# A change to a kernel

A Trainium2 kernel in raw Bass for eight cores. Each change is traced through the code before it is run; then its result is given, and at the end why.

## The inputs

From the reference program:

~~~python
kernel_name = 'mk_seq_preln_d1_jaxref_1024_f81518'
def setup_inputs(seed: int = 0):
    np.random.seed(seed)
    _w = jnp.asarray
    def _L0_attn_setup():
        import jax, jax.numpy as jnp
        import numpy as np
        EPS = 1e-08
        key = jax.random.key(seed)
        k0, k1, k2, k3 = jax.random.split(key, 4)
        B, S, D = (8, 2048, 1024)
        scale = 1.0 / np.sqrt(D)
        x = jax.random.normal(k0, (B, S, D), dtype=jnp.float32)
        Wq = jax.random.normal(k1, (D, D), dtype=jnp.float32) * scale
        Wk = jax.random.normal(k2, (D, D), dtype=jnp.float32) * scale
        Wv = jax.random.normal(k3, (D, D), dtype=jnp.float32) * scale
        return {'x': x, 'Wq': Wq, 'Wk': Wk, 'Wv': Wv}
    _L0_attn_in = _L0_attn_setup()
    def _L0_ffn_setup():
        import jax, jax.numpy as jnp
        import numpy as np
        BLOCK = 16
        _GRID = jnp.array([0.0, 0.5, 1.0, 1.5, 2.0, 3.0, 4.0, 6.0], dtype=jnp.float32)
        _MID = jnp.array([0.25, 0.75, 1.25, 1.75, 2.5, 3.5, 5.0], dtype=jnp.float32)
        def fp4_quant_dequant(x):
            shape = x.shape
            xb = x.reshape(shape[:-1] + (shape[-1] // BLOCK, BLOCK))
            scale = jnp.max(jnp.abs(xb), axis=-1, keepdims=True) / 6.0
            scale = jnp.maximum(scale, jnp.float32(1e-12))
            xn = xb / scale
            idx = jnp.searchsorted(_MID, jnp.abs(xn))
            q = _GRID[idx] * jnp.sign(xn) * scale
            return q.reshape(shape)
        def fp4_linear(x, w):
            xq = fp4_quant_dequant(x)
            wq = fp4_quant_dequant(w)
            return jnp.einsum('bsk,nk->bsn', xq, wq)
        key = jax.random.key(seed)
        k1, k2, k3, k4 = jax.random.split(key, 4)
        H, I = (1024, 2816)
        x = jax.random.normal(k1, (4, 4096, H), dtype=jnp.float32)
        w_gate = jax.random.normal(k2, (I, H), dtype=jnp.float32) * 0.02
        w_up = jax.random.normal(k3, (I, H), dtype=jnp.float32) * 0.02
        w_down = jax.random.normal(k4, (H, I), dtype=jnp.float32) * 0.02
        return {'x': x, 'w_gate': w_gate, 'w_up': w_up, 'w_down': w_down}
    _L0_ffn_in = _L0_ffn_setup()
    _d = {
        "L0_attn_x": _L0_attn_in["x"],
        "L0_attn_Wq": _L0_attn_in["Wq"],
        "L0_attn_Wk": _L0_attn_in["Wk"],
        "L0_attn_Wv": _L0_attn_in["Wv"],
        "L0_ffn_w_gate": _L0_ffn_in["w_gate"],
        "L0_ffn_w_up": _L0_ffn_in["w_up"],
        "L0_ffn_w_down": _L0_ffn_in["w_down"],
    }
    _x0 = _d["L0_attn_x"]
    _d["L0_attn_x"] = jax.random.normal(jax.random.fold_in(jax.random.key(seed), 1), (32, 2048, 1024), dtype=_x0.dtype)
    del _x0
    return _d
~~~

## The kernel

This version passes the check below. Parts that the changes do not touch are left out, as marked.

~~~python
import numpy as np
import ml_dtypes
import contextlib
import concourse.bass as bass
import concourse.mybir as mybir
from concourse.bass_utils import run_bass_kernel_spmd
dt = mybir.dt
F32, F16, I16 = dt.float32, dt.float16, dt.int16
ALU = mybir.AluOpType
ACT = mybir.ActivationFunctionType
AX = mybir.AxisListType
D = 1024
DFF = 2816
NCORES = 8
_c = np.float64(np.pi) / 512.0
PI_HI = float(np.float32(_c))
PI_LO = float(np.float32(_c - np.float64(np.float32(_c))))
SCALE_UP = 16384.0
ACT_CONSTS = [1e-8]
INV_N2 = 2.0 / 1024.0
_CONST_CACHE = {}
def host_consts():
    if _CONST_CACHE:
        return _CONST_CACHE
    e = np.arange(512, dtype=np.int64)
    f = np.concatenate([np.arange(0, 512, 2), np.arange(1, 512, 2)]).astype(np.int64)
    fc = np.concatenate([f, [512]])
    mc = ((256 - np.outer(e, fc) + 512) % 1024) - 512
    ms = ((-np.outer(e, f[1:]) + 512) % 1024) - 512
    mc[mc == -512] = 0
    ms[ms == -512] = 0
    MF = np.concatenate([mc, ms], axis=1).astype(np.int16)
    t = np.arange(128)
    U = ((t[:, None] <= t[None, :]) * (2.0 / 1024.0)).astype(np.float16)
    _CONST_CACHE.update(MF=MF, U=U, IDENT=np.eye(128, dtype=np.float16))
    return _CONST_CACHE
def build(nb, seq):
    NT = nb * (seq // 128)
    NCH = seq // 128
    rows = nb * seq
    nc = bass.Bass("TRN2", target_bir_lowering=False)
    h_x = nc.dram_tensor("x", [rows, D], F32, kind="ExternalInput").ap()
    h_wq = nc.dram_tensor("wq", [D, D], F32, kind="ExternalInput").ap()
    h_wk = nc.dram_tensor("wk", [D, D], F32, kind="ExternalInput").ap()
    h_wv = nc.dram_tensor("wv", [D, D], F32, kind="ExternalInput").ap()
    h_wg = nc.dram_tensor("wg", [DFF, D], F32, kind="ExternalInput").ap()
    h_wu = nc.dram_tensor("wu", [DFF, D], F32, kind="ExternalInput").ap()
    h_wd = nc.dram_tensor("wd", [D, DFF], F32, kind="ExternalInput").ap()
    h_mf = nc.dram_tensor("mf", [D // 2, D], I16, kind="ExternalInput").ap()
    h_u = nc.dram_tensor("u", [128, 128], F16, kind="ExternalInput").ap()
    h_id = nc.dram_tensor("ident", [128, 128], F16, kind="ExternalInput").ap()
    h_out = nc.dram_tensor("out", [rows, D], F32, kind="ExternalOutput").ap()
    h_x2 = nc.dram_tensor("x2spill", [rows, D], F32, kind="Internal").ap()
    h_wuT = nc.dram_tensor("wuT", [128, 8 * DFF], F16, kind="Internal").ap()
    h_wdT = nc.dram_tensor("wdT", [128, 22 * D], F16, kind="Internal").ap()
    es = contextlib.ExitStack()
    SB = lambda n, s, d=F32: es.enter_context(nc.sbuf_tensor(n, s, d))
    SEM = lambda n: es.enter_context(nc.semaphore(n))
    cpool = SB("cpool", [128, len(ACT_CONSTS)])
    for i, v in enumerate(ACT_CONSTS):
        nc.const_aps.register(F32, v, cpool[:, i:i + 1])
    u16 = SB("u16", [128, 128], F16)
    r16 = SB("r16", [128, 128], F16)
    id16 = SB("id16", [128, 128], F16)
    mhalf = SB("mhalf", [128, 1])
    NXA = 7
    NQ = 2
    lsum = [SB(f"lsum_{r}", [128, 1]) for r in range(2)]
    lneg = [SB(f"lneg_{r}", [128, 1]) for r in range(2)]
    lsq = [SB(f"lsq_{r}", [128, 1]) for r in range(2)]
    vtmp = SB("vtmp", [128, 1])
    rsn = SB("rsn", [128, 1])
    nmn = SB("nmn", [128, NXA])
    rp1 = SB("rp1", [128, NXA])
    qbm = SB("qbm", [128, 64])
    qinv = SB("qinv", [128, 64])
    qsd = [SB(f"qsd_{r}", [128, 64]) for r in range(2)]
    st2 = [SB(f"st2_{r}", [128, 12]) for r in range(2)]
    mv2 = [SB(f"mv2_{r}", [128, 2]) for r in range(2)]
    ve2 = [SB(f"ve2_{r}", [128, 1]) for r in range(2)]
    rs2 = [SB(f"rs2_{r}", [128, 1]) for r in range(2)]
    nm2 = [SB(f"nm2_{r}", [128, 1]) for r in range(2)]
    xbm = SB("xbm", [128, 64])
    xsd = SB("xsd", [128, 64])
    xiv = SB("xiv", [128, 64])
    hbm, hsd, hiv = qbm, qsd[0], qinv
    P0, P1, PSD = [es.enter_context(nc.psum_tensor(n, [128, D], F32)) for n in ("ps0", "ps1", "psd")]
    PST = [es.enter_context(nc.psum_tensor(f"pst{i}", [128, D], F16)) for i in range(2)]
    with contextlib.ExitStack() as scope1:
        S1 = lambda n, s, d=F32: scope1.enter_context(nc.sbuf_tensor(n, s, d))
        F16b = S1("f16b", [128, 4 * D], F16)
        We = [S1("we_0", [128, 4 * D], F16)]
        Wo = [S1("wo_0", [128, 4 * D], F16)]
        wf = [S1(f"wf_{i}", [128, 2, D]) for i in range(2)]
        qnp = S1("qnp", [128, D], F16)
    WgT = SB("wgT", [128, 8 * DFF], F16)
    with contextlib.ExitStack() as scopeA:
        SA = lambda n, s, d=F32: scopeA.enter_context(nc.sbuf_tensor(n, s, d))
        G16 = {k: SA(f"g16_{k}", [128, 8 * D], F16) for k in "kqv"}
        A16 = SA("a16", [128, 8 * 512], F16)
        with contextlib.ExitStack() as scopeW:
            wf.append(scopeW.enter_context(nc.sbuf_tensor("wf_2", [128, 2, D], F32)))
        x_last = SA(f"x_{NXA - 1}", [128, D])
        xpad = SA("xpad", [128, D])
        x_sb = [SA(f"x_{i}", [128, D]) for i in range(NXA - 1)] + [x_last]
        xln = [SA(f"xln_{r}", [128, D], F16) for r in range(2)]
        xlnT = [SA(f"xlnT_{r}", [128, 8, 128], F16) for r in range(2)]
        fkq = [SA(f"fkq_{r}", [128, 2, D], F16) for r in range(2)]
        qraw = [SA(f"qraw_{i}", [128, D]) for i in range(2)]
        qn = SA("qn", [128, D], F16)
        q16 = [SA(f"q16_{i}", [128, D], F16) for i in range(2)]
        qT = [SA(f"qT_{i}", [128, 8, 128], F16) for i in range(2)]
        with contextlib.ExitStack() as scopeP:
            SP_ = lambda n, s, d=F32: scopeP.enter_context(nc.sbuf_tensor(n, s, d))
            We.append(SP_("we_1", [128, 4 * D], F16))
            Wo.append(SP_("wo_1", [128, 4 * D], F16))
# ... lines 117 to 121 left out
        kq = [SA(f"kq_{r}", [128, 2, D], F16) for r in range(2)]
        z_s = [SA(f"z_{r}", [128, D], F16) for r in range(2)]
        zx = SA("zx", [128, D], F16)
        wx = SA("wx", [128, D], F16)
        w_s = [SA(f"w_{r}", [128, D], F16) for r in range(2)]
        wT = [SA(f"wT_{r}", [128, 8, 128], F16) for r in range(2)]
    SB2 = SB
    WuT = SB2("wuT_sb", [128, 8 * DFF], F16)
    WdT = SB2("wdT_sb", [128, 22 * D], F16)
    NX = 5
    xr = [SB2(f"xr_{i}", [128, D]) for i in range(1, NX)]
    xr = [SB2("xr_0", [128, D])] + xr
    xf = SB2("xf", [128, D])
    xn = SB2("xn", [128, D], F16)
    xq = [SB2(f"xq_{r}", [128, D], F16) for r in range(2)]
    xqT = [SB2(f"xqT_{r}", [128, 8, 128], F16) for r in range(2)]
    sil = [SB2(f"sil_{i}", [128, 512]) for i in range(3)]
    hf = [SB2(f"hf_{m}", [128, 1024]) for m in range(3)]
    hn = SB2("hn", [128, 1024], F16)
    hq = [SB2(f"hq_{m}", [128, 1024], F16) for m in range(2)]
    hqT = [SB2(f"hqT_{r}", [128, 22, 128], F16) for r in range(2)]
    JCH = [(o, min(512, DFF - o)) for o in range(0, DFF, 512)]
    SEC = [(0, 1024), (1024, 1024), (2048, 768)]
    NJ = len(JCH)
    jobs = [("u", i, 0, D) for i in range(22)] + [("g", i, 0, D) for i in range(22)]
    for i in range(8):
        for off in range(0, DFF, D):
            jobs.append(("d", i, off, min(D, DFF - off)))
    NW = len(jobs)
    h_wsrc = {"g": h_wg, "u": h_wu, "d": h_wd}
    NQST = [sum(1 for j in range(r, NW, 2) if jobs[j][0] != "g") for r in range(2)]
    NPRE = 8
    def jobs_of(i):
        if i < 0:
            return list(range(NPRE))
        return [NPRE + i] if NPRE + i < NW else []
    PRO = NT - 3
    assert NW - NPRE <= PRO - 1
    s_const, s_u, s_ang, s_sin = map(SEM, ("const", "u", "ang", "sin"))
    s_mf = [SEM(f"mf{i}") for i in range(4)]
    s_wf = [SEM(f"wf{i}") for i in range(3)]
    s_we, s_wo, s_gpe, s_g, s_r16 = map(SEM, ("we", "wo", "gpe", "g", "r16"))
    s_id, s_tr, s_te = map(SEM, ("idl", "tr", "te"))
    s_a = SEM("a")
    s_x = [SEM(f"xld{i}") for i in range(NXA)]
    s_st = [SEM(f"st{i}") for i in range(NXA)]
    s_ls, s_ln, s_lq, s_rs, s_xln = map(SEM, ("ls", "ln", "lq", "rs", "xln"))
    s_k, s_q, s_v, s_cu, s_cr, s_inv = map(SEM, ("k", "q", "v", "cu", "cr", "inv"))
    s_ek, s_eq, s_ev, s_sq, s_ua, s_ch = map(SEM, ("ek", "eq", "ev", "sq", "ua", "ch"))
    s_un, s_z, s_w, s_x2 = map(SEM, ("un", "z", "w", "x2"))
    s_qld = [SEM("qld0"), SEM("qld1")]
    s_qz = SEM("qz")
    s_qs = SEM("qs")
    s_qst = [SEM("qst0"), SEM("qst1")]
    s_wu = [SEM(f"wu{j}") for j in range(NJ)]
    s_wd = [SEM(f"wd{m}") for m in range(3)]
    s_xr = [SEM(f"xr{i}") for i in range(NX)]
    s_bn2, s_rs2, s_xf = map(SEM, ("bn2", "rs2", "xf"))
    s_xqz = SEM("xqz")
    s_gu, s_sil, s_h, s_hqz = map(SEM, ("gu", "sil", "h", "hqz"))
    s_dn, s_res = map(SEM, ("dn", "res"))
    s_out = [SEM(f"out{i}") for i in range(NX)]
    def b3(ap):
        return ap.rearrange("p (b k) -> p b k", k=16)
    def bc(ap, n):
        return ap.unsqueeze(2).broadcast_to((128, n, 16))
    def by_half(ap):
        return ap.rearrange("p (h g f) -> p g h f", h=2, g=2)
    def PSG(n):
        return (P0, P1, PSD)[n % 3]
    def jobs_k(i):
        return {0: [0, 1], 1: [5]}.get(i, [])
    def jobs_q(i):
        return {0: [2, 3], 1: [6]}.get(i, [])
    def jobs_v(i):
        return {0: [4], 1: [7]}.get(i, []) + (jobs_of(i - 1) if i >= 1 else [])
    def flips():
        yield from (("a", ec) for ec in range(4))
        yield from (("x", t) for t in range(2))
        for i in range(NT):
            yield from (("j", j) for j in jobs_k(i))
            if i >= 2:
                yield ("w", i - 2)
            yield from (("j", j) for j in jobs_q(i))
            if 1 <= i and i + 1 < NT:
                yield ("x", i + 1)
            yield from (("j", j) for j in jobs_v(i))
            if i == NT - 1:
                yield ("fx", 0)
        yield from (("w", NT - 2), ("w", NT - 1), ("fx", 1))
        for t in range(1, NT):
            if t == 1:
                yield from (("fh", 0, 0), ("fh", 0, 1))
# ... lines 215 to 222 left out
    TN = {key: n for n, key in enumerate(flips())}
    def made(key):
        return TN[key] + 1
    def flip(pe, key, src, nblk):
        n = TN[key]
        if n >= 2:
            pe.wait_ge(s_te, n - 1)
        for b in range(nblk):
            mm = pe.transpose(PST[n % 2][:, b * 128:(b + 1) * 128],
                              src[:, b * 128:(b + 1) * 128], id16[:])
        mm.then_inc(s_tr, 1)
    def unflip(s, key, dst, nblk):
        n = TN[key]
        s.wait_ge(s_tr, n + 1)
        s.copy(dst, PST[n % 2][:, 0:nblk * 128].rearrange("p (k n) -> p k n", k=nblk)).then_inc(s_te, 1)
    QZ, QM = 6, 4
    def qnb(j):
        return qnp if j < NPRE and j % 2 == 1 else qn
    def nst(j, r):
        return sum(1 for i in range(r, j, 2) if jobs[i][0] != "g")
    def quant_a(v, src, bm, sd, iv, dst, w, sem, base):
        nbk = w // 16
        v.tensor_reduce(bm[:, 0:nbk], b3(src), AX.X, ALU.max,
                        apply_absolute_value=True).then_inc(sem, 1)
        v.wait_ge(sem, base + 1)
        v.tensor_scalar(sd[:, 0:nbk], bm[:, 0:nbk], SCALE_UP / 6.0, SCALE_UP * 1e-12,
                        ALU.mult, ALU.max).then_inc(sem, 1)
        v.wait_ge(sem, base + 2)
        v.reciprocal(iv[:, 0:nbk], sd[:, 0:nbk]).then_inc(sem, 1)
        v.wait_ge(sem, base + 3)
        v.tensor_tensor(b3(dst), b3(src), bc(iv[:, 0:nbk], nbk), ALU.mult).then_inc(sem, 1)
    def quant_bits(v, n16, sem, base):
        bits = n16.bitcast(I16)
        v.wait_ge(sem, base + 4)
        v.tensor_scalar(bits, bits, 255.0, None, ALU.add).then_inc(sem, 1)
        v.wait_ge(sem, base + 5)
        v.tensor_scalar(bits, bits, -512, None, ALU.bitwise_and).then_inc(sem, 1)
    def quant_b(v, n16, sd, dst, w, sem, base):
        nbk = w // 16
        quant_bits(v, n16, sem, base)
        v.wait_ge(sem, base + 6)
        v.tensor_tensor(b3(dst), b3(n16), bc(sd[:, 0:nbk], nbk), ALU.mult).then_inc(sem, 1)
    def row(t):
        return t * 128
    def xrload(sp, t):
        if t >= NX:
            sp.wait_ge(s_out[t % NX], 16 * (t // NX))
        sp.wait_ge(s_st[t % NXA], 16 * (t // NXA + 1))
        sp.dma_start(xr[t % NX][:], h_x2[row(t):row(t) + 128, :]).then_inc(s_xr[t % NX], 16)
    def wu_load(g, j):
        o, w = JCH[j]
        g.dma_start(WuT[:, 8 * o:8 * (o + w)], h_wuT[:, 8 * o:8 * (o + w)]).then_inc(s_wu[j], 16)
    def wd_load(g):
        for m, (o, w) in enumerate(SEC):
            g0, g1 = o // 128, (o + w) // 128
            g.dma_start(WdT[:, g0 * D:g1 * D], h_wdT[:, g0 * D:g1 * D]).then_inc(s_wd[m], 16)
    def ffn_sync(sp):
        sp.wait_ge(s_un, 2 * NT)
        for t in range(3, NT):
            xrload(sp, t)
        for i in range(NX):
            n = len(range(i, NT, NX))
            if n:
                sp.wait_ge(s_out[i], 16 * n)
    def stats2(g, t):
        r = t % 2
        g.wait_ge(s_bn2, 3 * t + 3)
        if t >= 2:
            g.wait_ge(s_xf, t - 1)
        g.tensor_scalar(ve2[r][:], mv2[r][:, 1:2], 1e-5, None, ALU.add).then_inc(s_rs2, 1)
        g.wait_ge(s_rs2, 3 * t + 1)
        g.tensor_tensor(rs2[r][:], ve2[r][:], mhalf[:], ALU.pow).then_inc(s_rs2, 1)
        g.wait_ge(s_rs2, 3 * t + 2)
        g.tensor_scalar(nm2[r][:], mv2[r][:, 0:1], rs2[r][:], -1.0, ALU.mult,
                        ALU.mult).then_inc(s_rs2, 1)
    def xstore(g, t):
        g.wait_ge(s_x2, 3 * t + 3)
        g.dma_start(h_x2[row(t):row(t) + 128, :], x_sb[t % NXA][:]).then_inc(s_st[t % NXA], 16)
    def ffn_gpsimd(g):
        def store(t):
            g.wait_ge(s_res, t + 1)
            g.dma_start(h_out[row(t):row(t) + 128, :], xr[t % NX][:]).then_inc(s_out[t % NX], 16)
        xstore(g, NT - 1)
        g.wait_ge(s_inv, NT)
        for i in range(NXA):
            g.wait_ge(s_st[i], 16 * len(range(i, NT, NXA)))
        wd_load(g)
        for t in range(NT):
            if t >= 2:
                store(t - 2)
            if t + 2 < NT:
                stats2(g, t + 2)
        store(NT - 2)
        store(NT - 1)
    def xnorm(s, t):
        s.wait_ge(s_rs2, 3 * t + 3)
        if t >= 1:
            s.wait_ge(s_xqz, 7 * (t - 1) + 4)
        else:
            s.wait_ge(s_qs, NW)
        s.activation(xf[:], xr[t % NX][:], ACT.Identity, bias=nm2[t % 2][:],
                     scale=rs2[t % 2][:]).then_inc(s_xf, 1)
    def ev_fx(s, t):
        if t >= 2:
            s.wait_ge(s_gu, NJ * (t - 1))
        elif t == 0:
            for r in range(2):
                s.wait_ge(s_qst[r], 16 * NQST[r])
        unflip(s, ("fx", t), xqT[t % 2][:], 8)
    def ev_w(s, t):
        if t >= 2:
            s.wait_ge(s_inv, t - 1)
        unflip(s, ("w", t), wT[t % 2][:], 8)
    def ffn_scalar(s):
        def silu(t, j):
            o, w = JCH[j]
            n = NJ * t + j
            s.wait_ge(s_gu, n + 1)
            if n >= 3:
                s.wait_ge(s_h, n - 2)
            elif n >= 1:
                s.wait_ge(s_z, 4 * NT - 2)
            s.activation(sil[n % 3][:, 0:w], PSF(n)[:, 0:w], ACT.Silu).then_inc(s_sil, 1)
        def ev_h(t, m):
            o, w = SEC[m]
            if t >= 2:
                s.wait_ge(s_dn, t - 1)
            unflip(s, ("fh", t, m), hqT[t % 2][:, o // 128:(o + w) // 128, :], w // 128)
# ... lines 351 to 382 left out
    def xstats(v, t):
        r = t % 2
        v.wait_ge(s_xr[t % NX], 16 * (t // NX + 1))
        if t >= 2:
            v.wait_ge(s_rs2, 3 * (t - 1))
        v.bn_stats(st2[r][:, 0:6], xr[t % NX][:, 0:512]).then_inc(s_bn2, 1)
        v.bn_stats(st2[r][:, 6:12], xr[t % NX][:, 512:1024]).then_inc(s_bn2, 1)
        v.wait_ge(s_bn2, 3 * t + 2)
        v.bn_aggr(mv2[r][:], st2[r][:]).then_inc(s_bn2, 1)
    def xquant_a(v, t):
        v.wait_ge(s_xf, t + 1)
        if t >= 1:
            v.wait_ge(s_xqz, 7 * t)
        quant_a(v, xf[:], xbm, xsd, xiv, xn[:], D, s_xqz, 7 * t)
    def xquant_b(v, t):
        if t >= 2:
            v.wait_ge(s_tr, made(("fx", t - 2)))
        elif t == 0:
            v.wait_ge(s_te, made(("j", NW - 1)))
        quant_b(v, xn[:], xsd, xq[t % 2][:], D, s_xqz, 7 * t)
    def inv_dst(t):
        return PSD if t == NT - 1 else P1
    def x2(v, t):
        i = t % NXA
        ev, od = inv_dst(t)[:, 0:512], inv_dst(t)[:, 512:1024]
        x = x_sb[i]
        x3 = x[:].rearrange("p (h n) -> p h n", h=2)
        v.wait_ge(s_inv, t + 1)
        v.wait_ge(s_xln, t + 1)
        v.wait_ge(s_rs, 4 * t + 4)
        v.scalar_tensor_tensor(x3, x3, rp1[:, i:i + 1],
                               ev.unsqueeze(1).broadcast_to((128, 2, 512)), ALU.mult,
                               ALU.add).then_inc(s_x2, 1)
        v.wait_ge(s_x2, 3 * t + 1)
        v.scalar_tensor_tensor(x[:, 0:512], x[:, 0:512], nmn[:, i:i + 1], od, ALU.add,
                               ALU.add).then_inc(s_x2, 1)
        v.scalar_tensor_tensor(x[:, 512:1024], x[:, 512:1024], nmn[:, i:i + 1], od, ALU.add,
                               ALU.subtract).then_inc(s_x2, 1)
    def hmul(v, t, j):
        o, w = JCH[j]
        n = NJ * t + j
        m = j // 2
        v.wait_ge(s_sil, n + 1)
        if t >= 1:
            v.wait_ge(s_hqz, 7 * (3 * (t - 1) + m) + 4)
        v.tensor_tensor(hf[m][:, o - 1024 * m:o - 1024 * m + w], sil[n % 3][:, 0:w],
                        PSF(n)[:, 512:512 + w], ALU.mult).then_inc(s_h, 1)
    def ffn_vector(v):
        def hquant_a(t, m):
            o, w = SEC[m]
            n = 3 * t + m
            v.wait_ge(s_h, NJ * t + 2 * m + 2)
            if n >= 1:
                v.wait_ge(s_hqz, 7 * n)
            quant_a(v, hf[m][:, 0:w], hbm, hsd, hiv, hn[:, 0:w], w, s_hqz, 7 * n)
        def hquant_b(t, m):
            o, w = SEC[m]
            n = 3 * t + m
            if n >= 2:
                t2, m2 = divmod(n - 2, 3)
                v.wait_ge(s_tr, made(("fh", t2, m2)))
            quant_b(v, hn[:, 0:w], hsd, hq[n % 2][:, 0:w], w, s_hqz, 7 * n)
        def tail(t):
            v.wait_ge(s_dn, t + 1)
            v.tensor_tensor(xr[t % NX][:], xr[t % NX][:], PSN(t)[:], ALU.add).then_inc(s_res, 1)
        x2(v, NT - 2)
        hmul(v, 0, 1)
# ... lines 450 to 486 left out
    def PSU(u):
        return (P0, PSD, P1)[u % 3]
    def PSF(n):
        t, j = divmod(n, NJ)
        return (P0, P0, P1, P0, PSD, P1)[j] if t == 0 else PSU(7 * (t - 1) + j)
    def PSN(t):
        return PSU(7 * t + 6) if t < NT - 1 else PSU(7 * (NT - 1))
    def pair_free(pe, u):
        t, j = divmod(u - 3, 7)
        if u < 3:
            pe.wait_ge(s_h, 4 + u)
        elif j < 6:
            pe.wait_ge(s_h, NJ * (t + 1) + j + 1)
        else:
            pe.wait_ge(s_res, t + 1)
    def gu(pe, t, j):
# ... lines 503 to 505 left out
        if j == 0:
            pe.wait_ge(s_te, made(("fx", t)))
        if t == 0:
            pe.wait_ge(s_wu[j], 16)
# ... lines 510 to 527 left out
    def ffn_tensor(pe):
        def down(t):
            r = t % 2
            pe.wait_ge(s_te, made(("fh", t, 2)))
            if t == 0:
                for m in range(3):
# ... lines 534 to 541 left out
        def fx(t):
            pe.wait_ge(s_xqz, 7 * t + 7)
            flip(pe, ("fx", t), xq[t % 2], 8)
        def fh(t, m):
            n = 3 * t + m
            pe.wait_ge(s_hqz, 7 * n + 7)
            flip(pe, ("fh", t, m), hq[n % 2], SEC[m][1] // 128)
# ... lines 549 to 574 left out
    def sync(sp):
        def xload(t):
            i = t % NXA
            if t >= NXA:
                sp.wait_ge(s_st[i], 16 * (t // NXA))
            sp.dma_start(x_sb[i][:], h_x[row(t):row(t) + 128, :]).then_inc(s_x[i], 16)
        def qload(j):
            m, i, off, wid = jobs[j]
            if j >= 2:
                sp.wait_ge(s_qz, QZ * (j - 2) + QM)
            sp.dma_start(qraw[j % 2][:, 0:wid],
                         h_wsrc[m][i * 128:(i + 1) * 128, off:off + wid]).then_inc(s_qld[j % 2], 16)
        def qstore(j):
            m, i, off, wid = jobs[j]
            r = j % 2
            if m == "g":
                return
            sp.wait_ge(s_te, made(("j", j)))
            if m == "u":
                o, w = JCH[i * 128 // 512]
# ... lines 595 to 603 left out
        def wload(i):
            ki, c = divmod(i, 4)
            if i >= 3:
                sp.wait_ge(s_wo, i - 2)
            src = (h_wk, h_wq, h_wv)[ki].rearrange("(h e) d -> e h d", h=2)
            sp.dma_start(wf[i % 3][:], src[c * 128:(c + 1) * 128, :, :]).then_inc(s_wf[i % 3], 16)
# ... lines 610 to 613 left out
            if i == 9:
                xload(1)
        qload(0)
        qload(1)
        xload(2)
        qload(2)
        qload(3)
        xload(3)
        for j in range(4):
            qstore(j)
            qload(j + 4)
        qstore(4)
        prev = []
        for i in range(NT + 1):
            if 1 <= i and i + 3 < NT:
                xload(i + 3)
            if i == 0:
                qload(NPRE)
                qstore(5)
                qload(NPRE + 1)
                qstore(6)
            if i == 1:
                qstore(7)
            cur = jobs_of(i)
            for j in prev:
                qstore(j)
            if i == PRO - 1:
                for r in range(2):
                    sp.wait_ge(s_qst[r], 16 * NQST[r])
                xrload(sp, 0)
            if i == NT - 1:
                sp.wait_ge(s_tr, made(("x", NT - 1)))
                xrload(sp, 1)
            if i == NT:
                sp.wait_ge(s_v, NT)
                xrload(sp, 2)
            for j in cur:
                if j + 2 < NW:
                    qload(j + 2)
            prev = cur
        ffn_sync(sp)
    def gpsimd(g):
        for i, cv in enumerate(ACT_CONSTS):
            g.memset(cpool[:, i:i + 1], cv).then_inc(s_const, 1)
        g.memset(mhalf[:], -0.5).then_inc(s_const, 1)
        g.wait_ge(s_const, len(ACT_CONSTS) + 1)
        def ln_mean(t):
            r = t % 2
            g.wait_ge(s_ls, t + 1)
            if t >= 2:
                g.wait_ge(s_rs, 4 * (t - 1))
            g.tensor_scalar(lneg[r][:], lsum[r][:], -1.0 / D, None, ALU.mult).then_inc(s_ln, 1)
        def ln_scale(t):
            i = t % NXA
            r = t % 2
            g.wait_ge(s_lq, t + 1)
            if t >= 1:
                g.wait_ge(s_xln, t)
                g.wait_ge(s_rs, 4 * t)
            g.tensor_scalar(vtmp[:], lsq[r][:], 1.0 / D, 1e-5, ALU.mult, ALU.add).then_inc(s_rs, 1)
            g.wait_ge(s_rs, 4 * t + 1)
            g.tensor_tensor(rsn[:], vtmp[:], mhalf[:], ALU.pow).then_inc(s_rs, 1)
            g.wait_ge(s_rs, 4 * t + 2)
            g.wait_ge(s_ln, t + 1)
            g.tensor_tensor(nmn[:, i:i + 1], lneg[r][:], rsn[:], ALU.mult).then_inc(s_rs, 1)
            g.tensor_scalar(rp1[:, i:i + 1], rsn[:], 1.0, None, ALU.add).then_inc(s_rs, 1)
        def usum(t):
            g.wait_ge(s_sq, t + 1)
            g.tensor_tensor(uu[:, :, 1:512], uu[:, :, 1:512], uu[:, :, 513:1024],
                            ALU.add).then_inc(s_ua, 1)
        def wq_scale(j):
            m, i, off, wid = jobs[j]
            nbk = wid // 16
            g.wait_ge(s_qz, QZ * j + QZ)
            if j >= 2:
                g.wait_ge(s_tr, made(("j", j - 2)))
            g.tensor_tensor(b3(q16[j % 2][:, 0:wid]), b3(qnb(j)[:, 0:wid]),
                            bc(qsd[j % 2][:, 0:nbk], nbk), ALU.mult).then_inc(s_qs, 1)
        def normx(t):
            g.wait_ge(s_rs, 4 * t + 3)
            g.tensor_scalar(xln[t % 2][:], x_sb[t % NXA][:], rsn[:],
                            nmn[:, t % NXA:t % NXA + 1], ALU.mult, ALU.add).then_inc(s_xln, 1)
        for t in range(2):
            ln_mean(t)
            ln_scale(t)
            normx(t)
        for j in range(5):
            wq_scale(j)
        for i in range(NT + 2):
            if 1 <= i and i + 1 < NT:
                normx(i + 1)
            if i >= 3:
                xstore(g, i - 3)
            if i + 2 < NT:
                ln_mean(i + 2)
            if i == NT - 1:
                g.wait_ge(s_k, NT)
                wu_load(g, 0)
                wu_load(g, 1)
                g.wait_ge(s_q, NT)
                wu_load(g, 2)
                wu_load(g, 3)
            if i < NT:
                usum(i)
            if i + 2 < NT:
                ln_scale(i + 2)
            if i == 0:
                for j in range(5, NPRE):
                    wq_scale(j)
            for j in jobs_of(i):
                wq_scale(j)
            if i == PRO:
                stats2(g, 0)
            if i == NT - 1:
                stats2(g, 1)
            if i == NT:
                g.wait_ge(s_v, NT)
                wu_load(g, 4)
                wu_load(g, 5)
        ffn_gpsimd(g)
    def scalar(s):
        def lnsum(t):
            r = t % 2
            s.wait_ge(s_x[t % NXA], 16 * (t // NXA + 1))
            if t >= 2:
                s.wait_ge(s_tr, made(("x", t - 2)))
                s.wait_ge(s_ln, t - 1)
            s.activation(xln[r][:], x_sb[t % NXA][:], ACT.Identity,
                         accum_out=lsum[r][:]).then_inc(s_ls, 1)
        def lnsq(t):
            r = t % 2
            s.wait_ge(s_ln, t + 1)
            s.wait_ge(s_ls, t + 1)
            if t >= 2:
                s.wait_ge(s_rs, 4 * (t - 1))
            s.activation(xln[r][:], x_sb[t % NXA][:], ACT.Square, bias=lneg[r][:],
                         accum_out=lsq[r][:]).then_inc(s_lq, 1)
        def evac_g(n):
            s.wait_ge(s_gpe, n + 1)
            kn, dc = "kqv"[n // 8], n % 8
            s.copy(by_half(G16[kn][:, dc * D:(dc + 1) * D]),
                   PSG(n)[:].rearrange("p (g h f) -> p g h f", g=2, h=2)).then_inc(s_g, 1)
        for ec in range(4):
            s.dma_start(mfs[ec][:], h_mf[ec * 128:(ec + 1) * 128, :]).then_inc(s_mf[ec], 16)
        s.wait_ge(s_const, len(ACT_CONSTS) + 1)
        for ec in range(4):
            s.wait_ge(s_ang, 2 * ec + 2)
            s.activation(F16b[:, ec * D:(ec + 1) * D], angb[ec % 2][:], ACT.Sin).then_inc(s_sin, 1)
        for n in range(24):
            evac_g(n)
            if n == 11:
                lnsum(0)
            if n == 12:
                lnsq(0)
            if n == 13:
                lnsum(1)
            if n == 14:
                lnsq(1)
            if n == 7:
                for ec in range(4):
                    unflip(s, ("a", ec), A16[:].rearrange("p (k n) -> p k n", k=8)
                           [:, :, ec * 128:(ec + 1) * 128], 8)
        s.wait_ge(s_g, 24)
        def ev_x(t):
            if t >= 2:
                s.wait_ge(s_v, t - 1)
            unflip(s, ("x", t), xlnT[t % 2][:], 8)
        def ev_j(j):
            m, i, off, wid = jobs[j]
            r = j % 2
            if m == "g":
                dst = WgT[:].rearrange("p (k n) -> p k n", k=8)[:, :, i * 128:(i + 1) * 128]
            else:
                if nst(j, r) > 0:
                    s.wait_ge(s_qst[r], 16 * nst(j, r))
                dst = qT[r][:, 0:wid // 128, :]
            unflip(s, ("j", j), dst, wid // 128)
        ev_x(0)
        ev_x(1)
        for i in range(NT):
            r = i % 2
            s.wait_ge(s_k, i + 1)
            if i >= 2:
                s.wait_ge(s_un, 2 * (i - 1))
            s.copy(fkq[r][:, 0, :], P0[:]).then_inc(s_ek, 1)
            for j in jobs_k(i):
                ev_j(j)
            if i >= 2:
                ev_w(s, i - 2)
            if i + 2 < NT:
                lnsum(i + 2)
            s.wait_ge(s_q, i + 1)
            s.copy(fkq[r][:, 1, :], P1[:]).then_inc(s_eq, 1)
            for j in jobs_q(i):
                ev_j(j)
            if 1 <= i and i + 1 < NT:
                ev_x(i + 1)
            s.wait_ge(s_ek, i + 1)
            s.wait_ge(s_eq, i + 1)
            if i >= 1:
                s.wait_ge(s_ch, 4 * i)
            s.activation(uu[:], fkq[r][:], ACT.Square).then_inc(s_sq, 1)
            if i + 2 < NT:
                lnsq(i + 2)
            s.wait_ge(s_v, i + 1)
            if i >= 2:
                s.wait_ge(s_z, 4 * (i - 1))
            s.copy(fv[r][:], P0[:]).then_inc(s_ev, 1)
            u = uu[:, :, 0:513]
            s.wait_ge(s_ua, i + 1)
            s.activation(u, u, ACT.Ln).then_inc(s_ch, 1)
            s.wait_ge(s_ch, 4 * i + 1)
            s.activation(u, u, ACT.Exp, scale=0.5).then_inc(s_ch, 1)
            s.wait_ge(s_ch, 4 * i + 2)
            s.activation(u, u, ACT.Ln, bias=1e-8, scale=1.0).then_inc(s_ch, 1)
            s.wait_ge(s_ch, 4 * i + 3)
            if i >= 1:
                s.wait_ge(s_un, 2 * i)
            s.activation(nn[:, :, 0:513], u, ACT.Exp, scale=-1.0).then_inc(s_ch, 1)
            for j in jobs_v(i):
                ev_j(j)
            if i == NT - 1:
                ev_fx(s, 0)
            if i == PRO:
                xnorm(s, 0)
        xnorm(s, 1)
        ffn_scalar(s)
    def vector(v):
        def wfold(i):
            ki, c = divmod(i, 4)
            r = ki % 2
            v.wait_ge(s_wf[i % 3], 16 * (i // 3 + 1))
            if ki == 2:
                v.wait_ge(s_gpe, 8)
            v.tensor_tensor(We[r][:, c * D:(c + 1) * D], wf[i % 3][:, 0, :], wf[i % 3][:, 1, :],
                            ALU.add).then_inc(s_we, 1)
            v.tensor_tensor(Wo[r][:, c * D:(c + 1) * D], wf[i % 3][:, 0, :], wf[i % 3][:, 1, :],
                            ALU.subtract).then_inc(s_wo, 1)
        v.wait_ge(s_u, 16)
        v.tensor_scalar(r16[:], u16[:], -1.0, INV_N2, ALU.mult, ALU.add).then_inc(s_r16, 1)
        for ec in range(4):
            r = ec % 2
            v.wait_ge(s_mf[ec], 16)
            if ec >= 2:
                v.wait_ge(s_sin, ec - 1)
            v.tensor_scalar(angb[r][:], mfs[ec][:], PI_HI, None, ALU.mult).then_inc(s_ang, 1)
            v.wait_ge(s_ang, 2 * ec + 1)
            v.scalar_tensor_tensor(angb[r][:], mfs[ec][:], PI_LO, angb[r][:], ALU.mult,
                                   ALU.add).then_inc(s_ang, 1)
            wfold(ec)
        def wq_a(j):
            m, i, off, wid = jobs[j]
            nbk = wid // 16
            src, sd, iv, dst = qraw[j % 2][:, 0:wid], qsd[j % 2], qinv, qnb(j)[:, 0:wid]
            v.wait_ge(s_qld[j % 2], 16 * (j // 2 + 1))
            if j >= 1:
                v.wait_ge(s_qz, QZ * j)
            if j >= NPRE:
                v.wait_ge(s_qs, j)
            elif j >= 2:
                v.wait_ge(s_qs, j - 1)
            v.tensor_reduce(qbm[:, 0:nbk], b3(src), AX.X, ALU.max,
                            apply_absolute_value=True).then_inc(s_qz, 1)
            v.wait_ge(s_qz, QZ * j + 1)
            v.tensor_scalar(sd[:, 0:nbk], qbm[:, 0:nbk], SCALE_UP / 6.0, SCALE_UP * 1e-12,
                            ALU.mult, ALU.max).then_inc(s_qz, 1)
            v.wait_ge(s_qz, QZ * j + 2)
            v.reciprocal(iv[:, 0:nbk], sd[:, 0:nbk]).then_inc(s_qz, 1)
            v.wait_ge(s_qz, QZ * j + 3)
            v.tensor_tensor(b3(dst), b3(src), bc(iv[:, 0:nbk], nbk), ALU.mult).then_inc(s_qz, 1)
        def wq_b(j):
            m, i, off, wid = jobs[j]
            bits = qnb(j)[:, 0:wid].bitcast(I16)
            v.wait_ge(s_qz, QZ * j + QM)
            v.tensor_scalar(bits, bits, 255.0, None, ALU.add).then_inc(s_qz, 1)
            v.wait_ge(s_qz, QZ * j + QM + 1)
            v.tensor_scalar(bits, bits, -512, None, ALU.bitwise_and).then_inc(s_qz, 1)
        for i in range(4, 12):
            wfold(i)
        v.wait_ge(s_te, made(("a", 3)))
        A3 = A16[:].rearrange("p (k n) -> p k n", k=8)
        v.tensor_scalar(A3[0:1, 0:8:4, :], A3[0:1, 0:8:4, :], 0.5, None, ALU.mult).then_inc(s_a, 1)
        for j in range(NPRE):
            wq_a(j)
            wq_b(j)
        def unit(t):
            r = t % 2
            v.wait_ge(s_ch, 4 * t + 4)
            if t >= 2:
                v.wait_ge(s_w, 4 * (t - 1))
            v.tensor_tensor(kq[r][:, :, 0:513], fkq[r][:, :, 0:513], nn[:, :, 0:513],
                            ALU.mult).then_inc(s_un, 1)
            v.tensor_tensor(kq[r][:, :, 513:1024], fkq[r][:, :, 513:1024], nn[:, :, 1:512],
                            ALU.mult).then_inc(s_un, 1)
        def half2(ap):
            return ap.rearrange("p (h f) -> p h f", h=2)
        def zmul(t):
            r = t % 2
            k_, f_, z_ = kq[r][:, 0, :], fv[r][:], z_s[r]
            v.wait_ge(s_ev, t + 1)
            v.wait_ge(s_un, 2 * t + 2)
            if t >= 1:
                v.wait_ge(s_z, 4 * t)
            if t >= 2:
                if (t - 2) % NCH == NCH - 1:
                    v.wait_ge(s_cu, t - 1)
                else:
                    v.wait_ge(s_cr, (t - 2) - (t - 2) // NCH + 1)
            v.tensor_tensor(z_[:], k_, f_, ALU.mult).then_inc(s_z, 1)
            v.tensor_tensor(half2(zx[:]), half2(k_), half2(f_)[:, ::-1, :], ALU.mult).then_inc(s_z, 1)
            v.wait_ge(s_z, 4 * t + 1)
            v.tensor_tensor(z_[:, 1:512], z_[:, 1:512], z_[:, 513:1024], ALU.subtract).then_inc(s_z, 1)
            v.wait_ge(s_z, 4 * t + 3)
            v.tensor_tensor(z_[:, 513:1024], zx[:, 1:512], zx[:, 513:1024], ALU.add).then_inc(s_z, 1)
        def wmul(t):
            r = t % 2
            q_, w_ = kq[r][:, 1, :], w_s[r]
            v.wait_ge(s_cu, t + 1)
            if t >= 1:
                v.wait_ge(s_w, 4 * t)
            if t >= 2:
                v.wait_ge(s_tr, made(("w", t - 2)))
            v.tensor_tensor(w_[:], PSD[:], q_, ALU.mult).then_inc(s_w, 1)
            v.tensor_tensor(half2(wx[:]), half2(PSD[:])[:, ::-1, :], half2(q_), ALU.mult).then_inc(s_w, 1)
            v.wait_ge(s_w, 4 * t + 1)
            v.tensor_tensor(w_[:, 1:512], w_[:, 1:512], w_[:, 513:1024], ALU.add).then_inc(s_w, 1)
            v.wait_ge(s_w, 4 * t + 3)
            v.tensor_tensor(w_[:, 513:1024], wx[:, 1:512], wx[:, 513:1024],
                            ALU.subtract).then_inc(s_w, 1)
        for i in range(NT + 1):
            if i >= 3:
                x2(v, i - 3)
            if i >= 1:
                unit(i - 1)
                zmul(i - 1)
            if i == NT:
                hmul(v, 0, 0)
            js = jobs_of(i)
            for j in js:
                wq_a(j)
            if i == PRO + 1:
                xquant_a(v, 0)
            if i >= 1:
                wmul(i - 1)
            for j in js:
                wq_b(j)
            if i == PRO:
                xstats(v, 0)
            if i == PRO + 1:
                xquant_b(v, 0)
            if i == NT - 1:
                xstats(v, 1)
        ffn_vector(v)
    def tensor(pe):
        def fold(ki, c, dc, dst):
            we, wo = We[ki % 2], Wo[ki % 2]
            table = by_half(F16b[:, c * D:(c + 1) * D])
            pe.matmul(dst[:, 0:512], we[:, c * D + dc * 128:c * D + (dc + 1) * 128],
                      table[:, 0], start=(c == 0), stop=(c == 3))
            return pe.matmul(dst[:, 512:1024], wo[:, c * D + dc * 128:c * D + (dc + 1) * 128],
                             table[:, 1], start=(c == 0), stop=(c == 3))
        for ki in range(2):
            for dc in range(8):
                n = 8 * ki + dc
                if n >= 3:
                    pe.wait_ge(s_g, n - 2)
                for c in range(4):
                    if dc == 0:
                        pe.wait_ge(s_wo, 4 * ki + c + 1)
                        if ki == 0:
                            pe.wait_ge(s_sin, c + 1)
                    mm = fold(ki, c, dc, PSG(n))
                mm.then_inc(s_gpe, 1)
            if ki == 0:
                pe.wait_ge(s_id, 16)
                for ec in range(4):
                    pe.wait_ge(s_sin, ec + 1)
                    flip(pe, ("a", ec), F16b[:, ec * D:(ec + 1) * D], 8)
        for c in range(4):
# ... lines 993 to 1004 left out
        def fx_row(t):
            pe.wait_ge(s_xln, t + 1)
            flip(pe, ("x", t), xln[t % 2], 8)
        def fw(t):
            pe.wait_ge(s_w, 4 * t + 4)
            flip(pe, ("w", t), w_s[t % 2], 8)
        def fj(j):
            pe.wait_ge(s_qs, j + 1)
            flip(pe, ("j", j), q16[j % 2], jobs[j][3] // 128)
        def proj(t, kn, dst, sem):
            r = t % 2
            for kk in range(8):
                for hh in range(2):
                    mm = pe.matmul(
                        dst[:, hh * 512:(hh + 1) * 512], xlnT[r][:, kk, :],
                        G16[kn][:, kk * D + hh * 512: kk * D + (hh + 1) * 512],
                        start=(kk == 0), stop=(kk == 7))
            mm.then_inc(sem, 1)
        def cum(t):
            c = t % NCH
            r = t % 2
            pe.wait_ge(s_z, 4 * t + 4)
            if c == 0 and t >= 1:
                pe.wait_ge(s_w, 4 * t - 2)
            for hh in range(2):
                mm = pe.matmul(PSD[:, hh * 512:(hh + 1) * 512], u16[:],
                               z_s[r][:, hh * 512:(hh + 1) * 512],
                               start=(c == 0), stop=True, skip_group_check=True)
            mm.then_inc(s_cu, 1)
        def carry(t):
            c = t % NCH
            r = t % 2
            if c == NCH - 1:
                return
            pe.wait_ge(s_w, 4 * t + 2)
            for hh in range(2):
                mm = pe.matmul(PSD[:, hh * 512:(hh + 1) * 512], r16[:],
                               z_s[r][:, hh * 512:(hh + 1) * 512],
                               start=False, stop=True, skip_group_check=True)
            mm.then_inc(s_cr, 1)
        def inverse(t):
            r = t % 2
            pe.wait_ge(s_te, made(("w", t)))
            dst = inv_dst(t)
            for hh, blocks in enumerate(((0, 1, 4, 5), (2, 3, 6, 7))):
                for kk in blocks:
                    mm = pe.matmul(dst[:, hh * 512:(hh + 1) * 512], wT[r][:, kk, :],
                                   A16[:, kk * 512:(kk + 1) * 512],
                                   start=(kk == blocks[0]), stop=(kk == blocks[3]))
            mm.then_inc(s_inv, 1)
# ... lines 1055 to 1059 left out
        for i in range(NT):
            pe.wait_ge(s_te, made(("x", i)))
            if i >= 1:
                pe.wait_ge(s_ev, i)
# ... lines 1064 to 1109 left out
def kernel(L0_attn_x, L0_attn_Wq, L0_attn_Wk, L0_attn_Wv,
           L0_ffn_w_gate, L0_ffn_w_up, L0_ffn_w_down):
    x = np.ascontiguousarray(np.asarray(L0_attn_x, dtype=np.float32))
    B, S, _ = x.shape
# ... lines 1114 to 1136 left out
~~~

## The check

Each version is built for the chip and then run in the instruction-level simulator with its race detector on. The run must end, and the outputs must be finite and agree with the reference within bounds. A version can fail by a data race, a semaphore race, a deadlock, NaN or inf, wrong values, a read of memory that it has not written, or a refusal by the build. The simulator fills memory that was never written with NaN and refuses most reads of bytes that still belong to an earlier tile.

## Change 1, to the kernel above

~~~diff
--- before.py
+++ after.py
@@ -65,9 +65,8 @@
     mhalf = SB("mhalf", [128, 1])
     NXA = 7
     NQ = 2
-    lsum = [SB(f"lsum_{r}", [128, 1]) for r in range(2)]
-    lneg = [SB(f"lneg_{r}", [128, 1]) for r in range(2)]
-    lsq = [SB(f"lsq_{r}", [128, 1]) for r in range(2)]
+    stats = SB("stats", [128, 12])
+    mv = SB("mv", [128, 2])
     vtmp = SB("vtmp", [128, 1])
     rsn = SB("rsn", [128, 1])
     nmn = SB("nmn", [128, NXA])
@@ -165,7 +164,7 @@
     s_a = SEM("a")
     s_x = [SEM(f"xld{i}") for i in range(NXA)]
     s_st = [SEM(f"st{i}") for i in range(NXA)]
-    s_ls, s_ln, s_lq, s_rs, s_xln = map(SEM, ("ls", "ln", "lq", "rs", "xln"))
+    s_bn, s_rs, s_xln = map(SEM, ("bn", "rs", "xln"))
     s_k, s_q, s_v, s_cu, s_cr, s_inv = map(SEM, ("k", "q", "v", "cu", "cr", "inv"))
     s_ek, s_eq, s_ev, s_sq, s_ua, s_ch = map(SEM, ("ek", "eq", "ev", "sq", "ua", "ch"))
     s_un, s_z, s_w, s_x2 = map(SEM, ("un", "z", "w", "x2"))
@@ -657,25 +656,18 @@
             g.memset(cpool[:, i:i + 1], cv).then_inc(s_const, 1)
         g.memset(mhalf[:], -0.5).then_inc(s_const, 1)
         g.wait_ge(s_const, len(ACT_CONSTS) + 1)
-        def ln_mean(t):
-            r = t % 2
-            g.wait_ge(s_ls, t + 1)
-            if t >= 2:
-                g.wait_ge(s_rs, 4 * (t - 1))
-            g.tensor_scalar(lneg[r][:], lsum[r][:], -1.0 / D, None, ALU.mult).then_inc(s_ln, 1)
         def ln_scale(t):
             i = t % NXA
-            r = t % 2
-            g.wait_ge(s_lq, t + 1)
+            g.wait_ge(s_bn, 3 * t + 3)
             if t >= 1:
                 g.wait_ge(s_xln, t)
                 g.wait_ge(s_rs, 4 * t)
-            g.tensor_scalar(vtmp[:], lsq[r][:], 1.0 / D, 1e-5, ALU.mult, ALU.add).then_inc(s_rs, 1)
+            g.tensor_scalar(vtmp[:], mv[:, 1:2], 1e-5, None, ALU.add).then_inc(s_rs, 1)
             g.wait_ge(s_rs, 4 * t + 1)
             g.tensor_tensor(rsn[:], vtmp[:], mhalf[:], ALU.pow).then_inc(s_rs, 1)
             g.wait_ge(s_rs, 4 * t + 2)
-            g.wait_ge(s_ln, t + 1)
-            g.tensor_tensor(nmn[:, i:i + 1], lneg[r][:], rsn[:], ALU.mult).then_inc(s_rs, 1)
+            g.tensor_scalar(nmn[:, i:i + 1], mv[:, 0:1], rsn[:], -1.0, ALU.mult,
+                            ALU.mult).then_inc(s_rs, 1)
             g.tensor_scalar(rp1[:, i:i + 1], rsn[:], 1.0, None, ALU.add).then_inc(s_rs, 1)
         def usum(t):
             g.wait_ge(s_sq, t + 1)
@@ -691,10 +683,11 @@
                             bc(qsd[j % 2][:, 0:nbk], nbk), ALU.mult).then_inc(s_qs, 1)
         def normx(t):
             g.wait_ge(s_rs, 4 * t + 3)
+            if t >= 2:
+                g.wait_ge(s_tr, made(("x", t - 2)))
             g.tensor_scalar(xln[t % 2][:], x_sb[t % NXA][:], rsn[:],
                             nmn[:, t % NXA:t % NXA + 1], ALU.mult, ALU.add).then_inc(s_xln, 1)
         for t in range(2):
-            ln_mean(t)
             ln_scale(t)
             normx(t)
         for j in range(5):
@@ -704,8 +697,6 @@
                 normx(i + 1)
             if i >= 3:
                 xstore(g, i - 3)
-            if i + 2 < NT:
-                ln_mean(i + 2)
             if i == NT - 1:
                 g.wait_ge(s_k, NT)
                 wu_load(g, 0)
@@ -732,22 +723,6 @@
                 wu_load(g, 5)
         ffn_gpsimd(g)
     def scalar(s):
-        def lnsum(t):
-            r = t % 2
-            s.wait_ge(s_x[t % NXA], 16 * (t // NXA + 1))
-            if t >= 2:
-                s.wait_ge(s_tr, made(("x", t - 2)))
-                s.wait_ge(s_ln, t - 1)
-            s.activation(xln[r][:], x_sb[t % NXA][:], ACT.Identity,
-                         accum_out=lsum[r][:]).then_inc(s_ls, 1)
-        def lnsq(t):
-            r = t % 2
-            s.wait_ge(s_ln, t + 1)
-            s.wait_ge(s_ls, t + 1)
-            if t >= 2:
-                s.wait_ge(s_rs, 4 * (t - 1))
-            s.activation(xln[r][:], x_sb[t % NXA][:], ACT.Square, bias=lneg[r][:],
-                         accum_out=lsq[r][:]).then_inc(s_lq, 1)
         def evac_g(n):
             s.wait_ge(s_gpe, n + 1)
             kn, dc = "kqv"[n // 8], n % 8
@@ -761,14 +736,6 @@
             s.activation(F16b[:, ec * D:(ec + 1) * D], angb[ec % 2][:], ACT.Sin).then_inc(s_sin, 1)
         for n in range(24):
             evac_g(n)
-            if n == 11:
-                lnsum(0)
-            if n == 12:
-                lnsq(0)
-            if n == 13:
-                lnsum(1)
-            if n == 14:
-                lnsq(1)
             if n == 7:
                 for ec in range(4):
                     unflip(s, ("a", ec), A16[:].rearrange("p (k n) -> p k n", k=8)
@@ -800,8 +767,6 @@
                 ev_j(j)
             if i >= 2:
                 ev_w(s, i - 2)
-            if i + 2 < NT:
-                lnsum(i + 2)
             s.wait_ge(s_q, i + 1)
             s.copy(fkq[r][:, 1, :], P1[:]).then_inc(s_eq, 1)
             for j in jobs_q(i):
@@ -813,8 +778,6 @@
             if i >= 1:
                 s.wait_ge(s_ch, 4 * i)
             s.activation(uu[:], fkq[r][:], ACT.Square).then_inc(s_sq, 1)
-            if i + 2 < NT:
-                lnsq(i + 2)
             s.wait_ge(s_v, i + 1)
             if i >= 2:
                 s.wait_ge(s_z, 4 * (i - 1))
@@ -888,8 +851,21 @@
             v.tensor_scalar(bits, bits, 255.0, None, ALU.add).then_inc(s_qz, 1)
             v.wait_ge(s_qz, QZ * j + QM + 1)
             v.tensor_scalar(bits, bits, -512, None, ALU.bitwise_and).then_inc(s_qz, 1)
+        def lnstat(t):
+            i = t % NXA
+            v.wait_ge(s_x[i], 16 * (t // NXA + 1))
+            if t >= 1:
+                v.wait_ge(s_rs, 4 * t)
+            v.bn_stats(stats[:, 0:6], x_sb[i][:, 0:512]).then_inc(s_bn, 1)
+            v.bn_stats(stats[:, 6:12], x_sb[i][:, 512:1024]).then_inc(s_bn, 1)
+            v.wait_ge(s_bn, 3 * t + 2)
+            v.bn_aggr(mv[:], stats[:]).then_inc(s_bn, 1)
         for i in range(4, 12):
             wfold(i)
+            if i == 8:
+                lnstat(0)
+            if i == 10:
+                lnstat(1)
         v.wait_ge(s_te, made(("a", 3)))
         A3 = A16[:].rearrange("p (k n) -> p k n", k=8)
         v.tensor_scalar(A3[0:1, 0:8:4, :], A3[0:1, 0:8:4, :], 0.5, None, ALU.mult).then_inc(s_a, 1)
@@ -943,6 +919,8 @@
         for i in range(NT + 1):
             if i >= 3:
                 x2(v, i - 3)
+            if i + 2 < NT:
+                lnstat(i + 2)
             if i >= 1:
                 unit(i - 1)
                 zmul(i - 1)
~~~

### Trace

1. The diff in order.
 - The buffers `lsum`, `lneg` and `lsq` (six [128,1] F32, 24 bytes) go. `stats` [128,12] and `mv` [128,2] (56 bytes) come, single-buffered.
 - Semaphores `s_ls`, `s_ln`, `s_lq` go and `s_bn` comes.
 - GpSimd: `ln_mean` goes; `ln_scale` waits on `s_bn` and reads `mv`.
 - `normx` gains a wait on `s_tr` for ("x", t-2); three `ln_mean` call sites are removed in all.
 - ScalarE: `lnsum`, `lnsq` and their calls go, with the waits on `s_x`, `s_tr`, `s_ln`, `s_ls` and `s_rs`.
 - VectorE: `lnstat(t)` is added, called after `wfold(8)`, after `wfold(10)`, and in the main loop as `lnstat(i + 2)` after `x2(v, i - 3)`.

2. Space and operands. The changed buffers lie below both `scopeA` and the second-phase buffers, so both shift alike and their overlay is kept. `bn_stats` of 512 columns into six and `bn_aggr` of 12 into two are the forms `xstats` already has. The new `nmn` op, `mv[:, 0:1], rsn[:], -1.0, ALU.mult, ALU.mult`, has the form of `nm2` in `stats2`, all in SBUF. Nothing here touches PSUM from GpSimd, which the Trainium skill's PSUM page forbids.

3. Is single-buffered `stats` and `mv` safe? `lnstat(t)` waits `s_rs >= 4 * t`, so for t=1 it waits 4: all four of `ln_scale(0)`'s instructions have completed, including the `nmn` read of `mv`. `ln_scale(0)` itself waited `s_bn >= 3`, so the aggregate's read of `stats` is also over. Inside, `v.wait_ge(s_bn, 3 * t + 2)` covers the two `bn_stats` writes (t=0: 2; t=1: 5; t=30: 92). The read-after-write is closed by semaphore; the Trainium skill's VectorE page warns that the drain alone would not do it.

4. Removed waits. The load wait on `s_x` moves into `lnstat`, and `normx(t)` and `x2(t)` inherit it through `s_bn` and `s_rs`. The `xln` reuse wait moves into `normx`: `g.wait_ge(s_tr, made(("x", t - 2)))`. Overwriting `nmn`/`rp1` slot t%7 is ordered after `x2(t-7)`: `xload(t)` waits on `s_st`, raised by `xstore`, which waits `s_x2 >= 3*(t-7)+3`. Every removed edge on these buffers has a successor.

5. Prologue progress, t=0 and t=1. GpSimd runs `ln_scale(0)` (waits `s_bn >= 3`), `normx(0)`, `ln_scale(1)` (waits `s_bn >= 6`), `normx(1)`. VectorE gives 3 after `wfold(8)` and 6 after `wfold(10)`. `lnstat(1)` waits `s_rs >= 4`, from `ln_scale(0)`, which needs only 3.
 `xload(1)` sits at `if i == 9`, after `wload(9)`, which waits `s_wo >= 7`, that is `wfold(6)`; it comes before. The line issuing `xload(0)` is left out of sync; `s_x[0]` was needed before tile 0 in the earlier version too. No cycle shows here.

6. Prologue, weight jobs. Question: does `lnstat(2)` come early enough? After the `wfold` loop VectorE runs `for j in range(NPRE): wq_a(j); wq_b(j)` with NPRE=8, and only then the main loop, whose i=0 trip calls `lnstat(2)`. Inside `wq_a`, for 2 <= j < 8 the line is `v.wait_ge(s_qs, j - 1)`:
 - j=2 needs 1, j=3 needs 2, j=6 needs 5;
 - j=7 needs `s_qs >= 6`.

 GpSimd increments `s_qs` once per `wq_scale`. Before its main loop it runs `for j in range(5): wq_scale(j)`, giving 5. So `wq_a(6)` passes and `wq_a(7)` needs `wq_scale(5)`.

7. Where is `wq_scale(5)`? In GpSimd's loop at i=0: `normx` is skipped (needs i >= 1), `xstore` is skipped (needs i >= 3), then `usum(0)`, then `if i + 2 < NT: ln_scale(i + 2)`, that is `ln_scale(2)`, then `if i == 0: for j in range(5, NPRE): wq_scale(j)`. So `ln_scale(2)` stands ahead of `wq_scale(5)` on the same queue. The Trainium skill's PSUM page gives the GpSimd queue as strict FIFO, and an instruction stream does not step over its own wait.

8. What does `ln_scale(2)` wait for? `g.wait_ge(s_bn, 3 * t + 3)` with t=2 is `s_bn >= 9`. Increments of `s_bn` come only from `lnstat` in the printed code: 3 from tile 0, 3 from tile 1, so it stands at 6. The next three come from `lnstat(2)`, after `wq_a(7)`. The cycle:
 - VectorE at `wq_a(7)`: `s_qs` is 5, needs 6.
 - GpSimd at `ln_scale(2)` (or earlier): `s_bn` is 6, needs 9.

 VectorE reaches the increments only after GpSimd moves, and the reverse. In the kernel above, `ln_scale(2)` waited on `s_lq` from ScalarE's `lnsq(2)`, issued in ScalarE's i=0 trip without `wq_a(7)`, so no cycle existed.

9. Could a condition remove it? `i + 2 < NT` holds: NW = 22 + 22 + 24 = 68, and the assertion `NW - NPRE <= PRO - 1` with PRO = NT - 3 forces NT >= 64. `NPRE` and the five early `wq_scale` calls are constants in unchanged code. `s_bn` is new, so no older line increments it. The left-out parts hold no piece of the VectorE prologue or of the GpSimd loop. The cycle is complete in printed lines.

10. Later trips, had the prologue ended. At i=10 `lnstat(12)` waits `s_rs >= 48`, from `ln_scale(11)` in GpSimd's i=9 trip, which needs `lnstat(11)` from VectorE's i=9 trip and `usum(9)`, from ScalarE's ninth Square; `unit` and `wmul` up to tile 7 precede. The printed waits show no further cycle. The last call is `lnstat(NT-1)` at i = NT-3, matching the last `ln_scale`.

11. Weighing. No unordered access was found among the new reads and writes. The two-engine cycle of steps 6 to 8 is independent of timing: tile 2's statistics stand behind a job that needs GpSimd to have finished tile 2's scale. The forecast is that the run stops with VectorE in `wq_a(7)` and GpSimd held no later than `ln_scale(2)`, while the others starve.

Verdict before the run: it deadlocks (chance of passing: 2 in 100).

### Result

The version deadlocked.

~~~text
DeadlockException: Deadlock detected!
simulate(): machine quiescent with 5 timeline(s) still parked — deadlock:
  Core 0: PL waits for DVE, DVE waits for PL.
  Core 0: PL is stuck at I-653 (EventSemaphore, just before kernel.py:665): bn (Sem134) is 6 and must be >= 9. DVE I-6695 (BNStats, kernel.py:859) would add 1, but comes 14 instructions after I-6681, where DVE is stuck; 185 more instructions would add to it.
  Core 0: DVE is stuck at I-6681 (EventSemaphore, just before kernel.py:838): qs (Sem156) is 5 and must be >= 6. PL I-664 (TensorTensor, kernel.py:682) would add 1, but comes 11 instructions after I-653, where PL is stuck; 62 more instructions would add to it.
  Core 0: ACT is stuck at I-2543 (EventSemaphore, just before kernel.py:236): tr (Sem117) is 11 and must be >= 12. PE I-15984 (Matmult, kernel.py:230) would add 1, but comes 9 instructions after I-15975, where PE is stuck; 444 more instructions would add to it.
  Core 0: PE is stuck at I-15975 (EventSemaphore, just before kernel.py:230): qs (Sem156) is 5 and must be >= 6. PL I-664 (TensorTensor, kernel.py:682) would add 1, but comes 11 instructions after I-653, where PL is stuck; 62 more instructions would add to it.
  Core 0: SP is stuck at I-99 (EventSemaphore, just before kernel.py:600): te (Sem118) is 11 and must be >= 12. ACT I-2544 (TensorCopy, kernel.py:236) would add 1, but comes 1 instruction after I-2543, where ACT is stuck; 444 more instructions would add to it.
~~~

## Trying a fix

Steps 6 to 8 found this. PL's `bn` is 6 of 9 at `ln_scale(2)`; DVE's `qs` is 5 of 6 at `wq_a(7)`. The other three engines starve behind them. Issuing `wq_scale(5)` to `wq_scale(7)` before `ln_scale(2)` frees VectorE and keeps the new statistics.

~~~diff
--- before.py
+++ after.py
@@ -707,9 +707,9 @@
             if i < NT:
                 usum(i)
-            if i + 2 < NT:
-                ln_scale(i + 2)
             if i == 0:
                 for j in range(5, NPRE):
                     wq_scale(j)
+            if i + 2 < NT:
+                ln_scale(i + 2)
             for j in jobs_of(i):
                 wq_scale(j)
~~~

`wq_scale(5)` needs no tile-2 statistics, so it raises `s_qs` to 6. `wq_scale(7)` needs the flip of job 5, and PE was already parked there on `s_qs`. VectorE then reaches `lnstat(2)`, and `wq_a(8)` finds `s_qs` at 8. Buffers and counts stay unchanged. Later trips wait only on earlier ones in the printed lines; a cycle through left-out tensor lines, or a hidden race, remains the smaller risk. Chance of passing: 91 in 100.

The patched version passed the check.

The pass confirms that the reorder cures the cycle and keeps the new statistics; the patched version was not run on a chip. It gives up little freedom: `ln_scale(2)` now also waits behind job 5's flip, through `wq_scale(7)`, while `lnstat(2)` already followed `wq_b(7)`. The forecast's "Later trips wait only on earlier ones" is false: `ln_scale(i + 2)` waits for `lnstat(i + 2)` in VectorE's same trip.

## Why change 1 failed

Each engine runs its stream in order, so a wait also holds every increment queued behind it; that rule and the printed waits decide the case. Before the change, `ln_scale(2)` waited on `s_lq` from ScalarE, whose stream has no job past 3 ahead of `lnsq(2)`, so the same order was harmless. A chip would hang too (not run): the Trainium skill's hang page lists unsatisfiable semaphore waits as a cause.

The trace in hindsight. The forecast was right, and steps 6 to 8 decided it.

Step 1 is false in "three `ln_mean` call sites are removed in all": the diff removes two calls, `ln_mean(t)` and `ln_mean(i + 2)`, plus the definition.

Step 10 is false in "ScalarE's ninth Square": `usum(9)` waits `s_sq >= 10`, the tenth. Neither affects the finding.

Step 5's claim that `xload(1)` follows `wload(9)` leans on a loop partly left out.

The patched version keeps the change's `lnstat`, `normx` and `mv` code, and its pass showed no race or later cycle there.

To carry over. When a producer moves to another engine's queue, list what stands ahead of it there, prologue included, and check that none of those waits needs work queued behind the consumer.
